# A change to a kernel

A Trainium2 kernel in raw Bass. Each change is traced through the code before it is run; then its result is given, and at the end why.

## The inputs

The reference program's inputs, by name, type and shape:

~~~text
L0_attn_x: float32 [4, 1024, 128]
L0_attn_weight_q: float32 [128, 128]
L0_attn_weight_k: float32 [128, 128]
L0_attn_weight_v: float32 [128, 128]
L0_attn_theta: float32 [128]
L0_ffn_w1_w: float32 [512, 128]
L0_ffn_w1_s: float32 [512]
L0_ffn_w2_w: float32 [512, 128]
L0_ffn_w2_s: float32 [512]
L0_ffn_h1_w: float32 [512, 512]
L0_ffn_h1_s: float32 [512]
L0_ffn_h2_w: float32 [512, 512]
L0_ffn_h2_s: float32 [512]
L0_ffn_w3_w: float32 [128, 512]
L0_ffn_w3_s: float32 [128]
L1_attn_W_in: float32 [128, 256]
L1_attn_b_in: float32 [256]
L1_attn_conv_w: float32 [128, 4]
L1_attn_conv_b: float32 [128]
L1_attn_W_x: float32 [128, 32]
L1_attn_b_x: float32 [32]
L1_attn_A_log: float32 [128, 16]
L1_attn_D_param: float32 [128]
L1_attn_W_out: float32 [128, 128]
L1_attn_b_out: float32 [128]
L1_ffn_w_router: float32 [128]
L1_ffn_W1: float32 [128, 512]
L1_ffn_b1: float32 [512]
L1_ffn_W2: float32 [512, 128]
L1_ffn_b2: float32 [128]
~~~

## The kernel

This version passes the check below. Parts that the changes do not touch are left out, as marked.

~~~python
from contextlib import ExitStack
import numpy as np
import concourse.bass as bass
from concourse import mybir
F32 = mybir.dt.float32
F32R = mybir.dt.float32r
BF16 = mybir.dt.bfloat16
I32 = mybir.dt.int32
ALU = mybir.AluOpType
ACT = mybir.ActivationFunctionType
P = 128
BATCH = 4
SEQ = 1024
HALF = 512
CH = SEQ // P
CPH = HALF // P
HID = 512
KT = HID // P
NSTATE = 16
DPG = P // NSTATE
NGRP = P // DPG
TAPS = 4
TOPK = SEQ // 2
GAMMA = 0.96875
EPS = 1e-5
TINY = 2.0 ** -126
UNITS = 2 * BATCH
COLS = {}
_at = 0
for _name, _n in [("w1_s", KT), ("w2_s", KT), ("h1_s", KT), ("h2_s", KT), ("w3_s", 1), ("theta", 1),
                  ("b_in", 2), ("conv_w", TAPS), ("conv_b", 1), ("D", 1), ("b_out", 1), ("b1", KT),
                  ("b2", 1), ("b_x", 2), ("A_log", NGRP), ("gamma_col", 1)]:
    COLS[_name] = slice(_at, _at + _n)
    _at += _n
NCOLS = _at
PERIODS = range(-1, UNITS + 1)
LEAD = NGRP // 2
NPLAIN = 3
NSTATES = 8
QUAD = 4
NBEATS = CH
NYNT = 2
def group_of(k):
    return k % QUAD * (NGRP // QUAD) + k // QUAD
def units(p):
    def within(t, first=0):
        return t if first <= t < UNITS else None
    return within(p - 2), within(p - 1), within(p), within(p + 1), within(p + 2, 1)
def scanned(p, s):
    u = p if s >= LEAD else p - 1
    return (u, (s - LEAD) % NGRP) if 0 <= u < UNITS else (None, None)
def after(p, s):
    return (p, s + 1) if s < NGRP - 1 else (p + 1, 0)
def slots(p):
    return range(NGRP if p < UNITS else LEAD + 3)
def chunk_at(u, pos):
    own = u % 2 * CPH
    return own + pos if pos < CPH else (own + pos) % CH
def compare_slots(u):
    return (-5, -4, -3, -2) + ((0, 0, 0, 0) if u == UNITS - 1 else (10, 10, 10, 10))
def rank_slots(u):
    return (1, 1, 1, 1, 1, 1, 1, 1) if u == UNITS - 1 else (5, 5, 7, 7, 12, 12, 12, 12)
def weights_slot(u):
    return 1 if u == UNITS - 1 else 12
def down_slots(u):
    return {UNITS - 1: (2, 2), UNITS - 2: (13, 13)}.get(u, (13, 14))
def update_slot(u):
    return {UNITS - 1: 3, UNITS - 2: 14}.get(u, 15)
L0_ACT = [("xnT", 0), ("q", 0)]
L0_DVE = [("scores", 0), ("outer", 0)]
L1_ACT = []
L1_DVE = []
# ... lines 73 to 96 left out
HIDDEN = [(k, t, m) for t in range(UNITS) for k in ("z", "h1", "h2") for m in range(KT)]
def done(order, job):
    return order.index(job) + 1
def program(nc, x_tok, x_feat, small, w_in0, h_w, w3T, retention_w, l1_w, w2_l1, conv_rows, decay_mask, gamma_row,
            identity, before_mask, spread, gather, out):
    with ExitStack() as ctx:
        def sb(name, shape, dt=F32):
            return ctx.enter_context(nc.sbuf_tensor(name, shape, dt))
        def ps(name, shape, dt=F32):
            return ctx.enter_context(nc.psum_tensor(name, shape, dt))
        def sem(name):
            return ctx.enter_context(nc.semaphore(name))
# ... lines 109 to 128 left out
        gat = sb("gat", [P, 2 * P // QUAD - DPG])
# ... lines 130 to 134 left out
        decay = sb("decay", [P, NGRP])
# ... lines 136 to 138 left out
        W_IN, W_B, W_C, W_R, W_OUT, W_1 = (lw[:, 0:2 * P], lw[:, 2 * P:3 * P], lw[:, 3 * P:4 * P],
                                           lw[:, 4 * P:5 * P], lw[:, 5 * P:6 * P], lw[:, 6 * P:])
        xt = sb("xt", [P, CH, P])
        xg = xt
        xr = sb("xr", [P, 2, SEQ])
# ... lines 144 to 164 left out
        A, B = (hidAh, hidAl), (hidBh, hidBl)
# ... lines 166 to 183 left out
        yg = Bt
        Ct = sb("Ct", [P, SEQ])
        gate = sb("gate", [P, SEQ])
        g1 = sb("g1", [P, SEQ])
        hs = sb("hs", [P, NSTATES, HALF])
        carry = sb("carry", [P, NGRP])
# ... lines 190 to 192 left out
        bank1a = ps("bank1a", [P, HALF])
        bank1d = ps("bank1d", [P, HALF])
        xbank = [ps(f"xbank{i}", [P, HALF]) for i in range(2)]
        ybank = ps("ybank", [P, HALF])
        x_tok_in = [sem(f"x_tok_in{i}") for i in range(2)]
        x_feat_in = [sem(f"x_feat_in{i}") for i in range(4)]
        stored = [sem(f"stored{i}") for i in range(4)]
# ... lines 200 to 242 left out
        l1_act_done = sem("l1_act_done")
        l1_dve_full = sem("l1_dve_full")
        l1_dve_done = sem("l1_dve_done")
# ... lines 246 to 257 left out
        ranked = sem("ranked")
        mod_ready = sem("mod_ready")
        g1_ready = sem("g1_ready")
        xs_full = sem("xs_full")
        xb_ready = sem("xb_ready")
        xs_done = sem("xs_done")
        carried = sem("carried")
        p_ready = sem("p_ready")
        y_full = sem("y_full")
        d_ready = sem("d_ready")
        yg_ready = sem("yg_ready")
        o_ready = sem("o_ready")
        NPARAM = 6
        NPARAM_L1 = 6
        hs_ = lambda t: slice(t % 2 * HALF, (t % 2 + 1) * HALF)
        ck = lambda c: slice(c * P, (c + 1) * P)
        chunks = lambda t: range(t % 2 * CPH, (t % 2 + 1) * CPH)
        cs_ = lambda t: slice(t % 2 * CPH, (t % 2 + 1) * CPH)
        x_of = lambda t: xr[:, t // 2 % 2, hs_(t)]
        step = lambda u, k: u * NGRP + k
        def scale(name, m=0):
            s = COLS[name].start + m
            return col[:, s:s + 1]
        raw_h = [fh[:].rearrange("p k t -> p (k t)"), hs[:, 0:KT].rearrange("p a t -> p (a t)")]
        raw_w12, raw_w3 = Bt[:], Ct[:, 0:KT * P]
        raw_spr = g1[:, 0:NGRP // 2 * P]
        raw_conv = gate[:, 0:TAPS * P].rearrange("p (k d) -> p k d", k=TAPS)
        FFN_WEIGHTS = [(raw_w12, w12h[:].rearrange("p a n -> p (a n)"), w12l[:].rearrange("p a n -> p (a n)"))]
        for i in range(2):
            FFN_WEIGHTS.append((raw_h[i], hTh[:, i].rearrange("p k n -> p (k n)"),
                                hTl[:, i].rearrange("p k n -> p (k n)")))
        FFN_WEIGHTS.append((raw_w3, w3h[:].rearrange("p k n -> p (k n)"), w3l[:].rearrange("p k n -> p (k n)")))
        block = ctx.enter_context(nc.Block())
        @block.sync
        def _(sp):
            def load_tok(t):
                if t >= 2:
                    sp.wait_ge(l0_dve_full, done(L0_DVE, ("outer", t - 2)))
                sp.dma_start(xt[:, cs_(t)], x_tok[t // 2][:, cs_(t)]).then_inc(x_tok_in[t % 2], 16)
            def load_feat(t):
                if t >= 4:
                    sp.wait_ge(stored[t % 4], t // 4 * 16)
                sp.dma_start(x_of(t), x_feat[t // 2][:, hs_(t)]).then_inc(x_feat_in[t % 4], 16)
            def store(t):
                sp.wait_ge(o_ready, t + 1)
                sp.dma_start(out[t // 2][:, hs_(t)], x_of(t)).then_inc(stored[t % 4], 16)
            load_tok(0)
            load_tok(1)
            sp.dma_start(ident[:], identity).then_inc(params, 16)
            sp.dma_start(col[:], small).then_inc(params, 16)
            sp.dma_start(w_qk, retention_w[:, 0:2]).then_inc(params, 16)
            sp.dma_start(w_v[:], retention_w[:, 2]).then_inc(params, 16)
            sp.dma_start(raw_w12, w_in0).then_inc(raw_loaded[0], 16)
            for i in range(2):
                sp.dma_start(raw_h[i], h_w[:, i]).then_inc(raw_loaded[1 + i], 16)
            sp.dma_start(raw_w3, w3T).then_inc(raw_loaded[3], 16)
            for t in range(4):
                load_feat(t)
            for t in range(2, 6):
                load_tok(t)
            store(0)
            load_feat(4)
            load_tok(6)
            store(1)
            load_feat(5)
            load_tok(7)
            store(2)
            load_feat(6)
            store(3)
            load_feat(7)
            for t in range(4, UNITS):
                store(t)
            for i in range(4):
                sp.wait_ge(stored[i], UNITS // 4 * 16)
        @block.gpsimd
        def _(pool):
            pool.memset(half_neg[:], -0.5).then_inc(consts_set, 1)
            pool.memset(mem[:, 0, :], 0.0).then_inc(consts_set, 1)
            pool.memset(ones[:], 1.0).then_inc(consts_set, 1)
            pool.memset(earlier[:, 0:HALF - P], 0.0).then_inc(earlier_ready, 1)
            pool.memset(earlier[:, HALF:], TINY).then_inc(earlier_ready, 1)
            def rstd_l0(t):
                c = cs_(t)
                pool.wait_ge(eps0, t + 1)
                pool.tensor_tensor(rstd0[:, c], ve0[:, c], half_neg[:, c], ALU.pow).then_inc(rstd0_ready, 1)
                pool.wait_ge(rstd0_ready, t + 1)
                pool.wait_ge(negmean0_ready, t + 1)
                pool.tensor_tensor(shift0[:, c], negmean0[:, c], rstd0[:, c], ALU.mult).then_inc(shift0_ready, 1)
            def rstd_l1(t):
                c = cs_(t)
                pool.wait_ge(eps1, t + 1)
                pool.tensor_tensor(rstd1[:, c], ve1[:, c], half_neg[:, c], ALU.pow).then_inc(rstd1_ready, 1)
                pool.wait_ge(rstd1_ready, t + 1)
                pool.wait_ge(negmean1_ready, t + 1)
                pool.tensor_tensor(shift1[:, c], negmean1[:, c], rstd1[:, c], ALU.mult).then_inc(shift1_ready, 1)
            def low_xn(t):
                pool.wait_ge(l0_act_done, done(L0_ACT, ("xnT", t)))
                pool.tensor_tensor(xnTl[:], xnT[:], xnTh[:, hs_(t)].bitcast(F32),
                                   ALU.subtract).then_inc(xn_low, 1)
            def scale_q(t):
                pool.wait_ge(l0_dve_full, done(L0_DVE, ("scores", t)))
                v = lambda a: a[:, hs_(t)].rearrange("p (c i) -> p c i", i=P)
                pool.tensor_tensor(v(qg), v(q), grow[:].rearrange("p (o i) -> p o i", o=1).broadcast_to([P, CPH, P]),
                                   ALU.mult).then_inc(qg_ready, 1)
            def low_hidden(kind, t, m):
                k = HIDDEN.index((kind, t, m))
                if kind == "z":
                    pool.wait_ge(z_high, t * KT + m + 1)
                else:
                    pool.wait_ge(l0_act_done, done(L0_ACT, (kind, t, m)))
                high, low = pair[kind, t % 2]
                pool.tensor_tensor(low[:, m, :], plain[:, k % NPLAIN, :], high[:, m, :].bitcast(F32),
                                   ALU.subtract).then_inc(hidden_low, 1)
            def add_residual(t):
                pool.wait_ge(l0_dve_done, done(L0_DVE, ("s", t)))
                pool.wait_ge(x_feat_in[t % 4], (t // 4 + 1) * 16)
                pool.tensor_tensor(x_of(t), x_of(t), g0[:, hs_(t)], ALU.add).then_inc(x1_ready, 1)
            def add_tokens(t):
                pool.wait_ge(l1_dve_done, done(L1_DVE, ("ffn", t)))
                pool.tensor_tensor(g1[:, hs_(t)], g1[:, hs_(t)], ynT[:, t % NYNT, :], ALU.add).then_inc(mod_ready, 1)
            def add_output(t):
                pool.wait_ge(l1_dve_done, done(L1_DVE, ("out", t)))
                pool.tensor_tensor(x_of(t), g1[:, hs_(t)], x_of(t), ALU.add).then_inc(o_ready, 1)
            def weigh_states(u, k):
                i = step(u, k)
                h = hs[:, i % NSTATES, :]
                if k == 0:
                    pool.wait_ge(l1_act_done, done(L1_ACT, ("C", u)))
                pool.wait_ge(xs_done, i + 1)
                if u % 2 == 0:
                    pool.tensor_copy(carry[:, k:k + 1], h[:, HALF - 1:HALF]).then_inc(carried, 1)
                    pool.wait_ge(carried, u // 2 * NGRP + k + 1)
                pool.tensor_tensor(h, h, Ct[:, hs_(u)], ALU.mult).then_inc(p_ready, 1)
            def slot(p, s):
                e, t, n, v, w = units(p)
                u, k = scanned(p, s)
                if n is not None and s == 0:
                    add_residual(n)
                if v is not None:
                    if 1 <= s < 1 + KT:
                        low_hidden("z", v, s - 1)
                    elif 6 <= s < 6 + KT:
                        low_hidden("h1", v, s - 6)
                if w is not None and s == 11:
                    low_xn(w)
                if v is not None and 11 <= s < 11 + KT:
                    low_hidden("h2", v, s - 11)
                if n is not None and s == 2:
                    rstd_l1(n)
                if w is not None and s == 8:
                    rstd_l0(w)
                if u is not None:
                    weigh_states(u, k)
                if v is not None and v > 0 and s == 5:
                    scale_q(v)
                if s == 4 and e is not None and e != UNITS - 2:
                    add_output(e)
                if t is not None and s == update_slot(t):
                    add_tokens(t)
                if t is not None and t >= UNITS - 2 and s == (9 if t == UNITS - 1 else 15):
                    add_output(t)
            pool.wait_ge(consts_set, 3)
            rstd_l0(0)
            for i in (1, 2):
                raw, high, low = FFN_WEIGHTS[i]
                pool.wait_ge(weight_high, i + 1)
                pool.tensor_tensor(low, raw, high.bitcast(F32), ALU.subtract).then_inc(weight_low_h, 1)
            low_xn(0)
            scale_q(0)
            pool.wait_ge(l1_params, 16 * NPARAM_L1)
            pool.tensor_scalar(earlier[:, HALF - P:HALF], tri, TINY, None, ALU.mult).then_inc(earlier_ready, 1)
            pool.tensor_tensor(w_conv[:], lw[:, 0:P].rearrange("p (o d) -> p o d", o=1).broadcast_to([P, TAPS, P]),
                               raw_conv, ALU.mult).then_inc(w_conv_ready, 1)
            for p in PERIODS:
                for s in slots(p):
                    slot(p, s)
        @block.scalar
        def _(act):
            act.dma_start(mask[:], decay_mask).then_inc(params, 16)
# ... lines 437 to 440 left out
            act.wait_ge(params, 16 * NPARAM)
            act.activation(theta1[:], col[:, COLS["theta"]], ACT.Exp, scale=0.0).then_inc(theta_ready, 1)
            act.activation(aexp[:], col[:, COLS["A_log"]], ACT.Exp).then_inc(aexp_ready, 1)
            act.wait_ge(aexp_ready, 1)
            act.activation(decay[:], aexp[:], ACT.Exp, scale=-1.0).then_inc(decay_ready, 1)
            def high_weights(i):
                raw, high, _ = FFN_WEIGHTS[i]
                act.wait_ge(raw_loaded[i], 16)
                act.activation(high, raw, ACT.Copy).then_inc(weight_high, 1)
            def full0(job):
                act.wait_ge(l0_act_full, done(L0_ACT, job))
                return bank0a[L0_ACT.index(job) % 2]
            def take1(job, out_ap, func=ACT.Copy, **kw):
                act.wait_ge(l1_act_full, done(L1_ACT, job))
                act.activation(out_ap, bank1a[:], func, **kw).then_inc(l1_act_done, 1)
            def plain_free(k):
                if k >= NPLAIN:
                    act.wait_ge(hidden_low, k - NPLAIN + 1)
            def hidden(kind, t, m):
                k = HIDDEN.index((kind, t, m))
                plain_free(k)
                bank = full0((kind, t, m))
                act.activation(plain[:, k % NPLAIN, :], bank[:], ACT.Gelu, scale=scale(kind + "_s", m))
                act.activation(pair[kind, t % 2][0][:, m, :], bank[:], ACT.Gelu,
                               scale=scale(kind + "_s", m)).then_inc(l0_act_done, 1)
            def z_silu(t, m):
                k = HIDDEN.index(("z", t, m))
                plain_free(k)
                bank = full0(("z1", t, m))
                act.activation(plain[:, k % NPLAIN, :], bank[:], ACT.Silu, scale=scale("w1_s", m)).then_inc(l0_act_done, 1)
            def z_round(t, m):
                k = HIDDEN.index(("z", t, m))
                if m % 2 == 0:
                    act.wait_ge(z2_done, t * 2 + m // 2 + 1)
                else:
                    act.wait_ge(l0_dve_done, done(L0_DVE, ("z2", t, m)))
                act.activation(pair["z", t % 2][0][:, m, :], plain[:, k % NPLAIN, :], ACT.Copy).then_inc(z_high, 1)
            def gate_l0(t):
                bank = full0(("w3", t))
                act.activation(g0[:, hs_(t)], bank[:], ACT.Silu, scale=scale("w3_s")).then_inc(l0_act_done, 1)
            def retention_in(t):
                bank = full0(("xnT", t))
                act.activation(xnT[:], bank[:], ACT.Copy)
                act.activation(xnTh[:, hs_(t)], bank[:], ACT.Copy).then_inc(l0_act_done, 1)
            def retention_q(t):
                bank = full0(("q", t))
                act.activation(q[:, hs_(t)], bank[:], ACT.Copy).then_inc(l0_act_done, 1)
            def take_u(t):
                bank = full0(("u", t))
                act.activation(u_sum[:, hs_(t)], bank[:], ACT.Copy).then_inc(l0_act_done, 1)
            def to_tokens(t):
                bank = full0(("tok", t))
                act.activation(yn[:].rearrange("p c d -> p (c d)"), bank[:], ACT.Copy).then_inc(l0_act_done, 1)
            def norm_l0(t):
                act.wait_ge(shift0_ready, t + 1)
                for c in chunks(t):
                    last = act.activation(xn[:, c, :], xt[:, c, :], ACT.Identity, bias=shift0[:, c:c + 1],
                                          scale=rstd0[:, c:c + 1])
                last.then_inc(xn_ready, 1)
                act.wait_ge(xn_ready, t + 1)
                act.activation(xg[:, cs_(t)], xn[:, cs_(t)], ACT.Copy, scale=scale("gamma_col")).then_inc(xg_ready, 1)
            def norm_l1(t):
                act.wait_ge(shift1_ready, t + 1)
                for j, c in enumerate(chunks(t)):
                    last = act.activation(yn[:, j, :], yn[:, j, :], ACT.Identity, bias=shift1[:, c:c + 1],
                                          scale=rstd1[:, c:c + 1])
                last.then_inc(yn_ready, 1)
            def take_scores(t):
                if t >= 2:
                    act.wait_ge(beats_ready, (t - 1) * CH)
                take1(("score", t), srow[:, hs_(t)])
            def score_columns(t):
                act.wait_ge(l1_act_full, done(L1_ACT, ("score_col", t)))
                act.activation(scol[:, t // 2 % 2, cs_(t)], bank1a[:].rearrange("p (c i) -> p c i", i=P)[:, :, 0],
                               ACT.Copy).then_inc(l1_act_done, 1)
            def sigmoid_half(b):
                act.wait_ge(l1_act_done, done(L1_ACT, ("score", 2 * b + 1)))
                if b > 0:
                    act.wait_ge(o_ready, 2 * b)
                act.activation(g1[:], srow[:], ACT.Tanh, scale=0.5).then_inc(tanh_ready, 1)
                act.wait_ge(tanh_ready, b + 1)
                act.activation(g1[:], g1[:], ACT.Copy, bias=0.5, scale=0.5).then_inc(sig_ready, 1)
            def take_gate(t):
                take1(("gate", t), gate[:, hs_(t)], ACT.Silu, bias=scale("b_in", 1))
            def convolved(t):
                if t == 0:
                    act.wait_ge(b_conv_step, 5)
                    act.wait_ge(w_conv_ready, 1)
                if t >= 2:
                    act.wait_ge(yg_ready, t - 1)
                take1(("conv", t), xc[:, hs_(t)], ACT.Silu, bias=b_conv[:, 0:1])
                act.wait_ge(l1_act_done, done(L1_ACT, ("conv", t)))
                for half in range(2):
                    rows = slice(half * P // 2, (half + 1) * P // 2)
                    last = act.activation(xpair[rows, half, hs_(t)], xc[rows, hs_(t)], ACT.Copy)
                last.then_inc(x_high, 1)
            def take_B(t):
                if t >= 2:
                    act.wait_ge(l1_dve_full, done(L1_DVE, ("out", t - 2)))
                take1(("B", t), Bt[:, hs_(t)], ACT.Identity, bias=scale("b_x", 0))
            def take_C(t):
                if t >= 2:
                    act.wait_ge(p_ready, step(t - 1, 0))
                take1(("C", t), Ct[:, hs_(t)], ACT.Identity, bias=scale("b_x", 1))
            def mod_up(t, m):
                bank = full0(("ffn", t, m))
                act.activation(fh[:, m, :], bank[:], ACT.Gelu_apprx_tanh, bias=scale("b1", m)).then_inc(l0_act_done, 1)
            def mod_gate(t):
                act.wait_ge(mod_ready, t + 1)
                act.activation(g1[:, hs_(t)], g1[:, hs_(t)], ACT.Silu).then_inc(g1_ready, 1)
            def slot(p, s):
                e, t, n, v, w = units(p)
# ... lines 553 to 624 left out
        def _(pe):
            def open0a(job):
                i = L0_ACT.index(job)
                if i >= 2:
                    pe.wait_ge(l0_act_done, i - 1)
                return bank0a[i % 2]
            def open0d(job):
                i = L0_DVE.index(job)
                if i >= 1:
                    pe.wait_ge(l0_dve_done, i)
                return bank0d
            def open1a(job):
                i = L1_ACT.index(job)
                if i >= 1:
                    pe.wait_ge(l1_act_done, i)
                return bank1a
            def open1d(job):
                i = L1_DVE.index(job)
                if i >= 1:
                    pe.wait_ge(l1_dve_done, i)
                return bank1d
            def retention_in(t):
                pe.wait_ge(xn_ready, t + 1)
                bank = open0a(("xnT", t))
                for j, c in enumerate(chunks(t)):
                    last = pe.transpose(bank[:, ck(j)], xn[:, c, :], ident[:])
                last.then_inc(l0_act_full, 1)
            def retention_q(t):
                bank = open0a(("q", t))
                pe.wait_ge(l0_act_done, done(L0_ACT, ("xnT", t)))
                pe.matmul(bank[:], qk[:], xnT[:], start=True, stop=True).then_inc(l0_act_full, 1)
            def scores(t):
                bank = open0d(("scores", t))
                pe.wait_ge(l0_act_done, done(L0_ACT, ("q", t)))
                for j, c in enumerate(chunks(t)):
                    last = pe.matmul(bank[:, ck(j)], xnT[:, ck(j)], q[:, ck(c)], start=True, stop=True)
                last.then_inc(l0_dve_full, 1)
            def outer(t):
                pe.wait_ge(xg_ready, t + 1)
                bank = open0d(("outer", t))
                for j, c in enumerate(chunks(t)):
                    last = pe.matmul(bank[:, ck(j)], xg[:, c, :], xn[:, c, :], start=True, stop=True)
                last.then_inc(l0_dve_full, 1)
            def retention_out(t):
                bank = open0a(("u", t))
                pe.wait_ge(qg_ready, t + 1)
                pe.wait_ge(l0_dve_done, done(L0_DVE, ("outer", t)))
                for j, c in enumerate(chunks(t)):
                    pe.matmul(bank[:, ck(j)], xn[:, c, :], sc[:, c, :], start=True, stop=False)
                    last = pe.matmul(bank[:, ck(j)], mem[:, c, :], qg[:, ck(c)], start=False, stop=True)
                last.then_inc(l0_act_full, 1)
            def value(t):
                bank = open0d(("s", t))
                pe.wait_ge(l0_act_done, done(L0_ACT, ("u", t)))
                pe.matmul(bank[:], w_v[:], u_sum[:, hs_(t)], start=True, stop=True).then_inc(l0_dve_full, 1)
            def rest(exact):
                def split_product(bank, terms, start=True, stop=True):
                    passes = []
                    for wh, wl, xh, xl in terms:
                        passes += [(wh, xh), (wh, xl)] if exact else [(wh, xh), (wh, xl), (wl, xh)]
                    for n, (w, x) in enumerate(passes):
                        last = pe.matmul(bank[:], w, x, start=(start and n == 0), stop=(stop and n == len(passes) - 1))
                    return last
                def z1(t, m):
                    pe.wait_ge(xn_low, t + 1)
                    bank = open0a(("z1", t, m))
                    split_product(bank, [(w12h[:, 0, ck(m)], w12l[:, 0, ck(m)], xnTh[:, hs_(t)],
                                          xnTl[:])]).then_inc(l0_act_full, 1)
                def z2(t, m):
                    pe.wait_ge(xn_low, t + 1)
                    if m % 2 == 0:
                        if m > 0:
                            pe.wait_ge(z2_done, t * 2 + m // 2)
                        elif t > 1:
                            pe.wait_ge(l1_act_done, done(L1_ACT, ("score_col", t - 2)))
                        bank = bank1a
                    else:
                        bank = open0d(("z2", t, m))
                    split_product(bank, [(w12h[:, 1, ck(m)], w12l[:, 1, ck(m)], xnTh[:, hs_(t)],
                                          xnTl[:])]).then_inc(z2_full if m % 2 == 0 else l0_dve_full, 1)
                def split_ready(kind, t, m):
                    pe.wait_ge(hidden_low, HIDDEN.index((kind, t, m)) + 1)
# ... lines 707 to 717 left out
                def ffn_out(t):
                    bank = open0a(("w3", t))
                    high, low = pair["h2", t % 2]
                    for kt in range(KT):
                        split_ready("h2", t, kt)
                        last = split_product(bank, [(w3h[:, kt, :], w3l[:, kt, :], high[:, kt, :], low[:, kt, :])],
                                             kt == 0, kt == KT - 1)
                    last.then_inc(l0_act_full, 1)
                def to_tokens(t):
                    bank = open0a(("tok", t))
                    pe.wait_ge(x1_ready, t + 1)
                    for j in range(CPH):
                        last = pe.transpose(bank[:, ck(j)], x_of(t)[:, ck(j)], ident[:])
                    last.then_inc(l0_act_full, 1)
                def norm_to_features(t):
                    bank = open1a(("xnT", t))
                    pe.wait_ge(z2_done, min(t + 2, UNITS) * 2)
                    pe.wait_ge(yn_ready, t + 1)
                    for j in range(CPH):
                        last = pe.transpose(bank[:, ck(j)], yn[:, j, :], ident[:])
                    last.then_inc(l1_act_full, 1)
                def project(job, t, w):
                    bank = open1a((job, t))
                    pe.wait_ge(l1_act_done, done(L1_ACT, ("xnT", t)))
                    pe.matmul(bank[:], w, ynT[:, t % NYNT, :], start=True, stop=True).then_inc(l1_act_full, 1)
                def convolve(t, taps):
                    if TAPS - 1 in taps:
                        open1a(("conv", t))
                        pe.wait_ge(l1_act_done, done(L1_ACT, ("xnT", t)))
                        if t == 0:
                            pe.wait_ge(w_conv_ready, 1)
# ... lines 749 to 760 left out
                def project_x(job, t, w):
                    bank = open1a((job, t))
                    pe.wait_ge(l1_act_done, done(L1_ACT, ("conv", t)))
                    pe.matmul(bank[:], w, xc[:, hs_(t)], start=True, stop=True).then_inc(l1_act_full, 1)
                def score_column(t):
                    bank = open1a(("score_col", t))
                    pe.wait_ge(l1_act_done, done(L1_ACT, ("score", t)))
                    for j, c in enumerate(chunks(t)):
                        last = pe.transpose(bank[:, ck(j)], srow[:, ck(c)], ident[:])
                    last.then_inc(l1_act_full, 1)
                def rank(u, pos):
                    r = u * CH + pos
                    if pos == 0:
                        open1d(("rank", u))
                    pe.wait_ge(beats_ready, r + 1)
                    pe.matmul(bank1d[:], ones[:], beats[:, r % NBEATS, :], start=(pos == 0),
                              stop=(pos == CH - 1)).then_inc(l1_dve_full if pos == CH - 1 else ranked, 1)
                def mod_up(t, m):
                    bank = open0a(("ffn", t, m))
                    pe.wait_ge(l1_act_done, done(L1_ACT, ("xnT", t)))
                    pe.matmul(bank[:], W_1[:, ck(m)], ynT[:, t % NYNT, :], start=True, stop=True).then_inc(l0_act_full, 1)
                def mod_down(t, tiles):
                    if 0 in tiles:
                        open1d(("ffn", t))
                        pe.wait_ge(l0_act_done, done(L0_ACT, ("ffn", t, KT - 1)))
                    for kt in tiles:
                        last = pe.matmul(bank1d[:], w2l[:, kt, :], fh[:, kt, :], start=(kt == 0), stop=(kt == KT - 1))
                    if KT - 1 in tiles:
                        last.then_inc(l1_dve_full, 1)
                def spread_x(u, k):
                    i = step(u, k)
                    half, at = divmod(group_of(k), NGRP // 2)
                    if k == 0:
                        pe.wait_ge(x_low, u + 1)
                    if i >= 2:
                        pe.wait_ge(xs_done, i - 1)
                    pe.matmul(xbank[i % 2][:], spr[:, at, :], xpair[:, half, hs_(u)], start=True,
                              stop=True).then_inc(xs_full, 1)
                def gather_y(u, quad):
                    if quad == 0 and u > 0:
                        pe.wait_ge(yg_ready, u)
                    pe.wait_ge(p_ready, step(u, QUAD * (quad + 1)))
                    if quad == 0:
                        pe.wait_ge(d_ready, 1)
                        pe.matmul(ybank[:], d_diag[:], xc[:, hs_(u)], start=True, stop=False)
                    at = P // QUAD - DPG * (quad + 1)
                    for j in range(QUAD):
                        rows = slice(j * P // QUAD, (j + 1) * P // QUAD)
                        pe.matmul(ybank[rows, :], gat[:, at:at + P // QUAD], hs[:, step(u, QUAD * quad + j) % NSTATES, :],
                                  start=False, stop=(quad == NGRP // QUAD - 1)).then_inc(y_full, 1)
                def project_out(t):
                    bank = open1d(("out", t))
                    pe.wait_ge(yg_ready, t + 1)
                    pe.matmul(bank[:], W_OUT, yg[:, hs_(t)], start=True, stop=True).then_inc(l1_dve_full, 1)
                def slot(p, s):
                    e, t, n, v, w = units(p)
                    u, k = scanned(p, s)
                    u_next, k_next = scanned(*after(p, s))
                    if u_next is not None:
                        spread_x(u_next, k_next)
                    if t is not None:
                        for pos in range(CH):
                            if rank_slots(t)[pos] == s:
                                rank(t, pos)
                    if v is not None and s < KT:
                        z1(v, s)
                    if s == 1 and t is not None:
                        gather_y(t, 1)
                    if v is not None and s < KT:
# ... lines 830 to 858 left out
                        elif s == 7:
                            project("score", n, W_R)
                        elif s == 8:
                            score_column(n)
                    if s == 8 and t is not None:
                        gather_y(t, 3)
                    if v is not None and s == 9:
                        retention_out(v)
                    if t is not None:
                        for i in range(2):
                            if down_slots(t)[i] == s:
                                mod_down(t, (2 * i, 2 * i + 1))
                    if v is not None and 10 <= s < 10 + KT:
                        hidden("h2", v, s - 10)
                    if w is not None and s == 10:
                        retention_in(w)
                    if s == 12 and n is not None:
                        gather_y(n, 0)
                    if t is not None and t >= UNITS - 2 and s == (9 if t == UNITS - 1 else 15):
                        project_out(t)
                    if n is not None and s >= 14:
                        mod_up(n, 2 * (s - 14))
                        mod_up(n, 2 * (s - 14) + 1)
                    if v is not None and s == 15:
                        ffn_out(v)
                        value(v)
                for p in PERIODS:
                    for s in slots(p):
                        slot(p, s)
            pe.wait_ge(wk_ready, 1)
            pe.matmul(bank0d[:, 0:P], w_qk[:, 0, :], wk_th, start=True, stop=True).then_inc(qk_full, 1)
            pe.wait_ge(qk_ready, 1)
            retention_in(0)
            retention_q(0)
            scores(0)
            outer(0)
            pe.wait_ge(consts_set, 3)
            pe.wait_ge(l1_params, 16 * NPARAM_L1)
            pe.wait_ge(inexact_ready, 1)
            pe.matmul(bank1a[:, 0:len(FFN_WEIGHTS)], ones[:], inexact_b[:], start=True, stop=True).then_inc(inexact_full, 1)
            pe.wait_ge(inexact_known, 1)
            has_low = pe.value_load(inexact_i[0:1, 0:1], min_val=0, max_val=P * len(FFN_WEIGHTS))
# ... lines 901 to 905 left out
        def _(dve):
            def full0(job):
                dve.wait_ge(l0_dve_full, done(L0_DVE, job))
            def full1(job):
                dve.wait_ge(l1_dve_full, done(L1_DVE, job))
            def stats_l0(t):
                dve.wait_ge(x_tok_in[t % 2], (t // 2 + 1) * 16)
# ... lines 913 to 921 left out
                dve.wait_ge(aggr0, t + 1)
                dve.tensor_scalar(ve0[:, c], mv0[:, c, 1], EPS, None, ALU.add).then_inc(eps0, 1)
                dve.tensor_scalar(negmean0[:, c], mv0[:, c, 0], -1.0, None, ALU.mult).then_inc(negmean0_ready, 1)
            def mask_scores(t):
                full0(("scores", t))
                dve.tensor_tensor(sc[:, cs_(t), :], bank0d[:].rearrange("p (c i) -> p c i", i=P),
                                  mask[:].rearrange("p (o i) -> p o i", o=1).broadcast_to([P, CPH, P]),
                                  ALU.mult).then_inc(l0_dve_done, 1)
            def memory(t):
                steps = [(j, c) for j, c in enumerate(chunks(t)) if c < CH - 1]
                full0(("outer", t))
                for j, c in steps:
                    if j > 0:
                        dve.wait_ge(mem_step, t // 2 * (CH - 3) + (c if c < CPH else c - 1))
                    elif c > 0:
                        dve.wait_ge(l0_dve_done, done(L0_DVE, ("outer", t - 1)))
                    last = dve.scalar_tensor_tensor(mem[:, c + 1, :], mem[:, c, :], GAMMA ** P, bank0d[:, ck(j)],
                                                    ALU.mult, ALU.add)
                    last.then_inc(l0_dve_done if (j, c) == steps[-1] else mem_step, 1)
            def z_product(t, m):
                k = HIDDEN.index(("z", t, m))
                if m % 2 == 0:
                    dve.wait_ge(z2_full, t * 2 + m // 2 + 1)
                else:
                    full0(("z2", t, m))
                dve.wait_ge(l0_act_done, done(L0_ACT, ("z1", t, m)))
                dve.scalar_tensor_tensor(plain[:, k % NPLAIN, :], (bank1a if m % 2 == 0 else bank0d)[:],
                                         scale("w2_s", m), plain[:, k % NPLAIN, :],
                                         ALU.mult, ALU.mult).then_inc(z2_done if m % 2 == 0 else l0_dve_done, 1)
            def residual_l0(t):
                full0(("s", t))
                dve.wait_ge(l0_act_done, done(L0_ACT, ("w3", t)))
                dve.tensor_tensor(g0[:, hs_(t)], bank0d[:], g0[:, hs_(t)], ALU.mult).then_inc(l0_dve_done, 1)
            def stats_l1(t):
                dve.wait_ge(l0_act_done, done(L0_ACT, ("tok", t)))
# ... lines 957 to 965 left out
                dve.wait_ge(aggr1, t + 1)
                dve.tensor_scalar(ve1[:, c], mv1[:, c, 1], EPS, None, ALU.add).then_inc(eps1, 1)
                dve.tensor_scalar(negmean1[:, c], mv1[:, c, 0], -1.0, None, ALU.mult).then_inc(negmean1_ready, 1)
            def conv_biases():
                dve.tensor_scalar(b_taps[:], col[:, COLS["conv_w"]], scale("b_in"), -1.0, ALU.mult,
                                  ALU.mult).then_inc(b_conv_step, 1)
                dve.wait_ge(b_conv_step, 1)
                dve.tensor_copy(b_edge[:, 2:3], b_taps[:, 0:1]).then_inc(b_conv_step, 1)
                dve.wait_ge(b_conv_step, 2)
                for k in (1, 2):
                    dve.tensor_tensor(b_edge[:, 2 - k:3 - k], b_edge[:, 3 - k:4 - k], b_taps[:, k:k + 1],
                                      ALU.add).then_inc(b_conv_step, 1)
                    dve.wait_ge(b_conv_step, 2 + k)
                dve.tensor_tensor(b_taps[:, 3:4], b_edge[:, 0:1], b_taps[:, 3:4], ALU.add).then_inc(b_taps_summed, 1)
                dve.wait_ge(b_taps_summed, 1)
                dve.tensor_tensor(b_conv[:], scale("conv_b"), b_taps[:, 3:4], ALU.subtract).then_inc(b_conv_step, 1)
            def low_x(t):
                dve.wait_ge(x_high, t + 1)
                for half in range(2):
                    rows = slice(half * P // 2, (half + 1) * P // 2)
                    other = slice((1 - half) * P // 2, (2 - half) * P // 2)
                    last = dve.tensor_tensor(xpair[other, half, hs_(t)], xc[rows, hs_(t)],
                                             xpair[rows, half, hs_(t)].bitcast(F32), ALU.subtract)
                last.then_inc(x_low, 1)
            def compare(u, pos):
                r, c = u * CH + pos, chunk_at(u, pos)
                dve.wait_ge(l1_act_done, done(L1_ACT, ("score_col", u // 2 * 2 + c // CPH)))
                if u > 0 and pos < CH - 1:
                    dve.wait_ge(ranked, (u - 1) * (CH - 1) + pos + 1)
                elif u > 0:
                    full1(("rank", u - 1))
                s_i = scol[:, u // 2 % 2, c:c + 1]
                row = srow[:, hs_(u)]
                bt = beats[:, r % NBEATS, :]
                j = c - u % 2 * CPH
                if not 0 <= j < CPH:
                    dve.tensor_scalar(bt, row, s_i, None, ALU.is_le if j < 0 else ALU.is_lt).then_inc(beats_ready, 1)
                    return
                if r == 0:
                    dve.wait_ge(earlier_ready, 3)
                at = HALF - P - j * P
                dve.scalar_tensor_tensor(bt, row, s_i, earlier[:, at:at + HALF],
                                         ALU.subtract, ALU.is_lt).then_inc(beats_ready, 1)
            def token_weights(t):
                dve.wait_ge(sig_ready, t // 2 + 1)
                full1(("rank", t))
                dve.scalar_tensor_tensor(g1[:, hs_(t)], bank1d[:], float(TOPK), g1[:, hs_(t)],
                                         ALU.is_lt, ALU.mult).then_inc(l1_dve_done, 1)
            def mod_update(t):
                full1(("ffn", t))
                dve.wait_ge(l1_dve_done, done(L1_DVE, ("rank", t)))
                dve.scalar_tensor_tensor(g1[:, hs_(t)], bank1d[:], scale("b2"), g1[:, hs_(t)],
                                         ALU.add, ALU.mult).then_inc(l1_dve_done, 1)
            def times_b(u, k):
                i = step(u, k)
                if k == 0:
                    dve.wait_ge(l1_act_done, done(L1_ACT, ("B", u)))
                dve.wait_ge(xs_full, i + 1)
                dve.tensor_tensor(xbank[i % 2][:], xbank[i % 2][:], Bt[:, hs_(u)], ALU.mult).then_inc(xb_ready, 1)
            def scan(u, k):
                i = step(u, k)
                gr = group_of(k)
                if i >= NSTATES:
                    dve.wait_ge(y_full, i - NSTATES + 1)
                if u % 2 == 1:
                    dve.wait_ge(carried, u // 2 * NGRP + k + 1)
                dve.wait_ge(xb_ready, i + 1)
                dve.tensor_tensor_scan(hs[:, i % NSTATES, :], decay[:, gr:gr + 1].broadcast_to([P, HALF]), xbank[i % 2][:],
                                       0.0 if u % 2 == 0 else carry[:, k:k + 1], ALU.mult, ALU.add).then_inc(xs_done, 1)
            def gate_y(t):
                dve.wait_ge(y_full, step(t + 1, 0))
                dve.wait_ge(l1_act_done, done(L1_ACT, ("gate", t)))
                dve.tensor_tensor(yg[:, hs_(t)], ybank[:], gate[:, hs_(t)], ALU.mult).then_inc(yg_ready, 1)
            def output(t):
                full1(("out", t))
                dve.wait_ge(g1_ready, t + 1)
                dve.scalar_tensor_tensor(g1[:, hs_(t)], bank1d[:], scale("b_out"), g1[:, hs_(t)],
                                         ALU.add, ALU.mult).then_inc(l1_dve_done, 1)
            def slot(p, s):
                e, t, n, v, w = units(p)
                u, k = scanned(p, s)
                if u is not None:
                    times_b(u, k)
                if n is not None:
                    if s == 0:
                        residual_l0(n)
                    elif s == 2:
                        stats_l1(n)
                    elif s == 6:
                        low_x(n)
                if u is not None:
                    scan(u, k)
                if s == 4 and e is not None and e != UNITS - 2:
                    output(e)
                if v is not None and s < KT:
                    z_product(v, s)
                if v is not None and v > 0:
                    if s == 2:
                        mask_scores(v)
                    elif s == 4:
                        memory(v)
                if t is not None:
                    for pos in range(CH):
                        if compare_slots(t)[pos] == s:
                            compare(t, pos)
                    if s == weights_slot(t):
                        token_weights(t)
                    if s == (8 if t == UNITS - 1 else 9):
                        gate_y(t)
                    if s == update_slot(t):
                        mod_update(t)
                    if t >= UNITS - 2 and s == (9 if t == UNITS - 1 else 15):
                        output(t)
                if n is not None:
                    for pos in range(CPH):
                        if compare_slots(n)[pos] + NGRP == s:
                            compare(n, pos)
                if w is not None:
                    if s == 7:
                        stats_l0(w)
            dve.wait_ge(consts_set, 3)
            stats_l0(0)
            dve.wait_ge(params, 16 * NPARAM)
            dve.wait_ge(theta_ready, 1)
            dve.tensor_scalar(wk_th, w_qk[:, 1, :], theta1[:, 0:1], theta1[:, 0:1], ALU.mult, ALU.mult).then_inc(wk_ready, 1)
            dve.wait_ge(qk_full, 1)
            dve.tensor_copy(qk[:], bank0d[:, 0:P]).then_inc(qk_ready, 1)
            def low_weights(i):
                raw, high, low = FFN_WEIGHTS[i]
                if i in (1, 2):
                    dve.wait_ge(weight_low_h, i)
                else:
                    dve.wait_ge(weight_high, i + 1)
                    dve.tensor_tensor(low, raw, high.bitcast(F32), ALU.subtract).then_inc(weight_low, 1)
                    dve.wait_ge(weight_low, 1 if i == 0 else 2)
                dve.tensor_reduce(inexact[:, i:i + 1], low.bitcast(F32), mybir.AxisListType.X, ALU.max,
                                  apply_absolute_value=True).then_inc(inexact_step, 1)
            low_weights(0)
            mask_scores(0)
# ... lines 1105 to 1109 left out
            dve.wait_ge(inexact_full, 1)
            dve.tensor_reduce(inexact[:, 0:1], bank1a[:, 0:len(FFN_WEIGHTS)], mybir.AxisListType.X, ALU.add).then_inc(inexact_step, 1)
            dve.wait_ge(inexact_step, len(FFN_WEIGHTS) + 1)
            dve.tensor_copy(inexact_i[:], inexact[:, 0:1]).then_inc(inexact_known, 1)
# ... lines 1114 to 1128 left out
        for part in range(2):
# ... lines 1130 to 1136 left out
def kernel(**inputs):
# ... lines 1138 to 1142 left out
    def columns(v):
        return v.reshape(-1, P).T
    def k_tiles(w):
        return w.reshape(-1, P, w.shape[1]).transpose(1, 0, 2)
# ... lines 1147 to 1171 left out
    for name, value in arrays.items():
        arrays[name] = np.ascontiguousarray(value)
        aps[name] = nc.dram_tensor(name, arrays[name].shape, mybir.dt.from_np(arrays[name].dtype),
                                   kind="ExternalInput").ap()
    out = nc.dram_tensor("out", (BATCH, P, SEQ), F32, kind="ExternalOutput").ap()
# ... lines 1177 to 1180 left out
~~~

## The check

Each version is built for the chip and then run in the instruction-level simulator with its race detector on. The run must end, and the outputs must be finite and agree with the reference within bounds. A version can fail by a data race, a semaphore race, a deadlock, NaN or inf, wrong values, a read of memory that it has not written, or a refusal by the build. The simulator fills memory that was never written with NaN and refuses most reads of bytes that still belong to an earlier tile.

## Change 1, to the kernel above

~~~diff
--- before.py
+++ after.py
@@ -25,6 +25,7 @@
 EPS = 1e-5
 TINY = 2.0 ** -126
 UNITS = 2 * BATCH
+LAST = UNITS * NGRP - 1
 COLS = {}
 _at = 0
 for _name, _n in [("w1_s", KT), ("w2_s", KT), ("h1_s", KT), ("h2_s", KT), ("w3_s", 1), ("theta", 1),
@@ -273,6 +274,8 @@
         ck = lambda c: slice(c * P, (c + 1) * P)
         chunks = lambda t: range(t % 2 * CPH, (t % 2 + 1) * CPH)
         cs_ = lambda t: slice(t % 2 * CPH, (t % 2 + 1) * CPH)
+        quarter = lambda h: slice(HALF + h * HALF // 2, HALF + (h + 1) * HALF // 2)
+        half_of = lambda h: slice(h * HALF // 2, (h + 1) * HALF // 2)
         x_of = lambda t: xr[:, t // 2 % 2, hs_(t)]
         step = lambda u, k: u * NGRP + k
         def scale(name, m=0):
@@ -325,10 +328,13 @@
             load_feat(6)
             store(3)
             load_feat(7)
-            for t in range(4, UNITS):
+            for t in range(4, UNITS - 1):
                 store(t)
+            for h in range(2):
+                sp.wait_ge(o_ready, UNITS + h)
+                sp.dma_start(out[BATCH - 1][:, quarter(h)], xr[:, (BATCH - 1) % 2, quarter(h)]).then_inc(stored[3], 16)
             for i in range(4):
-                sp.wait_ge(stored[i], UNITS // 4 * 16)
+                sp.wait_ge(stored[i], UNITS // 4 * 16 + (16 if i == 3 else 0))
         @block.gpsimd
         def _(pool):
             pool.memset(half_neg[:], -0.5).then_inc(consts_set, 1)
@@ -384,6 +390,12 @@
                 if k == 0:
                     pool.wait_ge(l1_act_done, done(L1_ACT, ("C", u)))
                 pool.wait_ge(xs_done, i + 1)
+                if i == LAST:
+                    for part in range(2):
+                        pool.wait_ge(xs_done, i + 1 + part)
+                        pool.tensor_tensor(h[:, half_of(part)], h[:, half_of(part)], Ct[:, quarter(part)],
+                                           ALU.mult).then_inc(p_ready, 1)
+                    return
                 if u % 2 == 0:
                     pool.tensor_copy(carry[:, k:k + 1], h[:, HALF - 1:HALF]).then_inc(carried, 1)
                     pool.wait_ge(carried, u // 2 * NGRP + k + 1)
@@ -414,8 +426,8 @@
                     add_output(e)
                 if t is not None and s == update_slot(t):
                     add_tokens(t)
-                if t is not None and t >= UNITS - 2 and s == (9 if t == UNITS - 1 else 15):
-                    add_output(t)
+                if e == UNITS - 2 and s == 0:
+                    add_output(e)
             pool.wait_ge(consts_set, 3)
             rstd_l0(0)
             for i in (1, 2):
@@ -799,15 +811,28 @@
                 def gather_y(u, quad):
                     if quad == 0 and u > 0:
                         pe.wait_ge(yg_ready, u)
-                    pe.wait_ge(p_ready, step(u, QUAD * (quad + 1)))
+                    pe.wait_ge(p_ready, min(step(u, QUAD * (quad + 1)), LAST))
                     if quad == 0:
                         pe.wait_ge(d_ready, 1)
                         pe.matmul(ybank[:], d_diag[:], xc[:, hs_(u)], start=True, stop=False)
                     at = P // QUAD - DPG * (quad + 1)
-                    for j in range(QUAD):
+                    last_quad = step(u, QUAD * (quad + 1)) - 1 == LAST
+                    for j in range(QUAD - 1 if last_quad else QUAD):
                         rows = slice(j * P // QUAD, (j + 1) * P // QUAD)
                         pe.matmul(ybank[rows, :], gat[:, at:at + P // QUAD], hs[:, step(u, QUAD * quad + j) % NSTATES, :],
                                   start=False, stop=(quad == NGRP // QUAD - 1)).then_inc(y_full, 1)
+                    if last_quad:
+                        rows = slice((QUAD - 1) * P // QUAD, P)
+                        for part in range(2):
+                            pe.wait_ge(p_ready, LAST + 1 + part)
+                            pe.matmul(ybank[rows, half_of(part)], gat[:, at:at + P // QUAD],
+                                      hs[:, LAST % NSTATES, half_of(part)], start=False, stop=True).then_inc(y_full, 1)
+                def project_last():
+                    open1d(("out", UNITS - 1))
+                    for part in range(2):
+                        pe.wait_ge(yg_ready, UNITS + part)
+                        pe.matmul(bank1d[:, half_of(part)], W_OUT, yg[:, quarter(part)], start=True,
+                                  stop=True).then_inc(l1_dve_full, 1)
                 def project_out(t):
                     bank = open1d(("out", t))
                     pe.wait_ge(yg_ready, t + 1)
@@ -874,8 +899,10 @@
                         retention_in(w)
                     if s == 12 and n is not None:
                         gather_y(n, 0)
-                    if t is not None and t >= UNITS - 2 and s == (9 if t == UNITS - 1 else 15):
+                    if t == UNITS - 2 and s == 15:
                         project_out(t)
+                    if t == UNITS - 1 and s == 9:
+                        project_last()
                     if n is not None and s >= 14:
                         mod_up(n, 2 * (s - 14))
                         mod_up(n, 2 * (s - 14) + 1)
@@ -1030,12 +1057,39 @@
                 if u % 2 == 1:
                     dve.wait_ge(carried, u // 2 * NGRP + k + 1)
                 dve.wait_ge(xb_ready, i + 1)
+                if i == LAST:
+                    state = hs[:, i % NSTATES, :]
+                    for part in range(2):
+                        first = carry[:, k:k + 1]
+                        if part == 1:
+                            dve.wait_ge(xs_done, i + 1)
+                            first = state[:, HALF // 2 - 1:HALF // 2]
+                        dve.tensor_tensor_scan(state[:, half_of(part)], decay[:, gr:gr + 1].broadcast_to([P, HALF // 2]),
+                                               xbank[i % 2][:, half_of(part)], first, ALU.mult,
+                                               ALU.add).then_inc(xs_done, 1)
+                    return
                 dve.tensor_tensor_scan(hs[:, i % NSTATES, :], decay[:, gr:gr + 1].broadcast_to([P, HALF]), xbank[i % 2][:],
                                        0.0 if u % 2 == 0 else carry[:, k:k + 1], ALU.mult, ALU.add).then_inc(xs_done, 1)
             def gate_y(t):
                 dve.wait_ge(y_full, step(t + 1, 0))
                 dve.wait_ge(l1_act_done, done(L1_ACT, ("gate", t)))
                 dve.tensor_tensor(yg[:, hs_(t)], ybank[:], gate[:, hs_(t)], ALU.mult).then_inc(yg_ready, 1)
+            def finish_last():
+                t = UNITS - 1
+                dve.wait_ge(l1_act_done, done(L1_ACT, ("gate", t)))
+                for part in range(2):
+                    dve.wait_ge(y_full, LAST + 1 + part)
+                    dve.tensor_tensor(yg[:, quarter(part)], ybank[:, half_of(part)], gate[:, quarter(part)],
+                                      ALU.mult).then_inc(yg_ready, 1)
+                dve.wait_ge(g1_ready, t + 1)
+                for part in range(2):
+                    dve.wait_ge(l1_dve_full, done(L1_DVE, ("out", t)) + part)
+                    dve.scalar_tensor_tensor(g1[:, quarter(part)], bank1d[:, half_of(part)], scale("b_out"),
+                                             g1[:, quarter(part)], ALU.add, ALU.mult).then_inc(l1_dve_done, 1)
+                    dve.wait_ge(l1_dve_done, done(L1_DVE, ("out", t)) + part)
+                    dve.wait_ge(o_ready, t)
+                    x_half = xr[:, (BATCH - 1) % 2, quarter(part)]
+                    dve.tensor_tensor(x_half, g1[:, quarter(part)], x_half, ALU.add).then_inc(o_ready, 1)
             def output(t):
                 full1(("out", t))
                 dve.wait_ge(g1_ready, t + 1)
@@ -1070,12 +1124,14 @@
                             compare(t, pos)
                     if s == weights_slot(t):
                         token_weights(t)
-                    if s == (8 if t == UNITS - 1 else 9):
+                    if t == UNITS - 1 and s == 8:
+                        finish_last()
+                    elif t < UNITS - 1 and s == 9:
                         gate_y(t)
                     if s == update_slot(t):
                         mod_update(t)
-                    if t >= UNITS - 2 and s == (9 if t == UNITS - 1 else 15):
-                        output(t)
+                    if t == UNITS - 1 and s == 0:
+                        output(e)
                 if n is not None:
                     for pos in range(CPH):
                         if compare_slots(n)[pos] + NGRP == s:
~~~

### Trace

1. Hunks in order.
- `LAST = UNITS * NGRP - 1` = 127.
- `quarter(h)` gives columns 512+256h to 768+256h; `half_of(h)` gives 256h to 256h+256.
- SP: the store of unit 7 becomes two DMAs on `stored[3]` behind `o_ready` 8 and 9; the final wait on `stored[3]` is 48.
- Pool `weigh_states`: step 127 becomes two in-place products on `h`, each incrementing `p_ready`.
- Pool `slot`: `add_output(6)` moves to period 8, slot 0; `add_output(7)` goes.
- PE `gather_y`: the last wait is capped at 127, and the last state's matmul is split in two column halves of `ybank`. New `project_last` writes `bank1d` in two halves.
- DVE `scan`: step 127 becomes two scans, the second seeded from the first one's last column.
- DVE `finish_last`: gate, output and residual add in halves. `output(6)` moves to period 8, slot 0.

2. Store counts. Is the tail of `stored[3]` right? Unit 3 gives 16 and the two new DMAs give 32, so 48 in all, and `UNITS // 4 * 16 + 16` = 48. Both DMAs share a semaphore in flight, but only the full total is awaited. `load_feat(7)` waits for 16 before either is issued. The source `xr[:, 1, quarter(h)]` is `x_of(7)`, as 7//2%2 = 1 and `hs_(7)` starts at 512. Closed.

3. `o_ready` now has two incrementing engines. Pool makes seven increments, for units 0 to 6. DVE has `dve.wait_ge(o_ready, t)` with t = 7 before its first, so the eighth and ninth follow all of Pool's. SP's waits for 1 to 7 can be met only by Pool's increments. Closed by that wait.

4. Does moving `output(6)` deadlock or reorder `bank1d`? Period 7 has t = 6: the feed-forward update is at slot 14, then PE issues `project_out(6)` at slot 15. Period 8, slot 0: DVE runs step (7,8), then compares for unit 7, positions 4 to 7, then `output(6)`. Those compares need `ranked` up to 6*7+7 = 49 and the full ("rank", 6), all issued by PE in period 7, slots up to 12. PE's `rank(7, 0)` is at slot 1 and its `open1d` waits for DVE's previous completion, which is `output(6)` at slot 0. `token_weights(7)` comes at slot 1, so the order out 6, rank 7, ffn 7 holds. Pool's `weigh_states(7, 8)` at slot 0 needs only DVE's scan, issued before `output(6)`. ACT's `slot` is left out, but its `mod_gate(6)` is unchanged and is now needed later than before. No cycle appears.

5. Counts of step 127, met at period 8, slot 7 (u = 7, k = 15). Previous steps leave `xs_done` = 127 and `p_ready` = 127. The scans raise `xs_done` to 128 and 129; Pool's products raise `p_ready` to 128 and 129. `gather_y(7, 3)` computes min(128, 127) = 127, then handles states 124, 125 and 126, raising `y_full` to 127. Its last two matmuls wait for `p_ready` 128 and 129 and raise `y_full` to 128 and 129. `finish_last` waits for exactly those. For every other quad the cap changes nothing, since its largest value is 124. The counts agree.

6. Who touches the first half of the last state once `xs_done` reaches 128? The slot is 127 % 8 = 7. DVE, part 0, writes `state[:, 0:256]` with `.then_inc(xs_done, 1)`. DVE, part 1, then runs
`dve.wait_ge(xs_done, i + 1)` and takes `first = state[:, HALF // 2 - 1:HALF // 2]`, which is column 255 of slot 7. The wait for 128 makes the seed visible from DVE's own earlier write, so that same-engine dependency is covered.

7. Pool at the same value runs `pool.wait_ge(xs_done, i + 1 + part)` with part 0, again 128, then `pool.tensor_tensor(h[:, half_of(part)], h[:, half_of(part)], Ct[:, quarter(part)], ALU.mult)`. Here `h` is `hs[:, 7, :]`, the same slot, and `half_of(0)` is columns 0 to 255. Pool therefore writes column 255 while DVE's second scan reads it.
Does anything hold Pool back? Its next wait, 129, stands after this product. Does anything hold DVE back? Its waits for `xb_ready` and `carried` were satisfied before part 0, and it never waits on `p_ready` here. Both instructions are released by the same increment, so nothing orders them in either direction. If Pool wins, the seed is the state times C and the second half is wrong. The unsplit code had no such pair: Pool's product followed the whole scan, and the carry for even units was copied out by Pool itself before the product. This is an unordered SBUF read and write of one column on all partitions.

8. Could the shared DVE and Pool SBUF port serve as an order? It decides access in issue order and gives no dependency. It does not close step 7.

9. `ybank` in `finish_last`. After `y_full` 128, DVE reads `ybank[:, 0:256]` on all partitions. PE's last matmul writes `ybank[96:128, 256:512]` after `p_ready` 129, which does not depend on DVE's read. The PSUM page of the Trainium skill says that two engines on one bank and quadrant collide even at disjoint columns. Quadrant 3 is shared here, and nothing separates the two.

10. `bank1d` in `project_last`. PE issues part 1 once `yg_ready` is 9. DVE has raised it to 9 before waiting for `l1_dve_full`, and then reads `bank1d[:, 0:256]` after part 0's matmul alone. PE may be writing columns 256 to 511 of the same bank: another unordered pair on one bank. The second `start=True` clears written bits but not data, and part 0 is already complete, so its values are not lost by the flag.

11. Rest of `finish_last`. `l1_dve_full` is awaited at done and done+1, matching PE's two increments. `g1` is reread only after `l1_dve_done` at done and done+1, so the DVE dependency is covered. `x_half` holds the residual sum, which Pool wrote before its later `o_ready` increments. ACT's `g1_ready` 8 needs Pool's `add_tokens(7)` at slot 3, before slot 8. The DVE operands are legal: one PSUM tensor at most in each instruction, and the seed is one column per partition, as `carry` is.

12. Weighing. Counts, store split and moved output hold, and no deadlock or build fault shows. The earliest fault is at step 127: Pool's in-place product over columns 0 to 255 against the second scan's seed read of column 255, both released by `xs_done` 128. The missing order exists on every schedule. The bank overlaps on `ybank` and `bank1d` come later and are of the same class. Wrong values would be only a timing-dependent consequence; the forecast is a data race reported first.

Verdict before the run: it fails with a data race (chance of passing: 3 in 100).

### Result

The version failed with a data race.

~~~text
RaceCondition: Single-core race (core 0)
WRITE(hs) without proper synchronization with prior op READ(hs) which is DVE instruction #636, but this WRITE is only synchronized with DVE instructions through #635.
Prior Instruction I-8264 : DVE TensorScalarPtr wait:S[xs_done]>=128 out=[dt.float32@hs_set+3840:[[4096, 128], [1, 256]]] in=[dt.float32@decay_set+15:[[16, 128], [0, 256]], dt.float32@hs_set+3839:[[4096, 128], [1, 1]], dt.float32@xbank1_set+256:[[512, 128], [1, 256]]] op0=AluOpType.mult reverse0=False op1=AluOpType.add reverse1=False apply_transpose=False is_tensor_scalar_addr=False is_scalar_tensor_tensor=True is_tensor_tensor_scan=True negate_second_output=False  update:S[xs_done]++1
Current Instruction I-873 :  PL TensorTensor wait:S[xs_done]>=128 out=[dt.float32@hs_set+3584:[[4096, 128], [1, 256]]] in=[dt.float32@hs_set+3584:[[4096, 128], [1, 256]], dt.float32@Ct_set+512:[[1024, 128], [1, 256]]] op=AluOpType.mult  update:S[p_ready]++1
~~~

## Why change 1 failed

Another version passed the same check. Against the failing version:

~~~diff
--- before.py
+++ after.py
@@ -26,6 +26,7 @@
 TINY = 2.0 ** -126
 UNITS = 2 * BATCH
 LAST = UNITS * NGRP - 1
+MIDDLE = HALF // 2 - 1
 COLS = {}
 _at = 0
 for _name, _n in [("w1_s", KT), ("w2_s", KT), ("h1_s", KT), ("h2_s", KT), ("w3_s", 1), ("theta", 1),
@@ -274,8 +275,8 @@
         ck = lambda c: slice(c * P, (c + 1) * P)
         chunks = lambda t: range(t % 2 * CPH, (t % 2 + 1) * CPH)
         cs_ = lambda t: slice(t % 2 * CPH, (t % 2 + 1) * CPH)
-        quarter = lambda h: slice(HALF + h * HALF // 2, HALF + (h + 1) * HALF // 2)
-        half_of = lambda h: slice(h * HALF // 2, (h + 1) * HALF // 2)
+        half_of = lambda h: slice(h * MIDDLE, MIDDLE + h * (HALF - MIDDLE))
+        quarter = lambda h: slice(HALF + h * MIDDLE, HALF + MIDDLE + h * (HALF - MIDDLE))
         x_of = lambda t: xr[:, t // 2 % 2, hs_(t)]
         step = lambda u, k: u * NGRP + k
         def scale(name, m=0):
@@ -826,12 +827,13 @@
                         for part in range(2):
                             pe.wait_ge(p_ready, LAST + 1 + part)
                             pe.matmul(ybank[rows, half_of(part)], gat[:, at:at + P // QUAD],
-                                      hs[:, LAST % NSTATES, half_of(part)], start=False, stop=True).then_inc(y_full, 1)
+                                      hs[:, LAST % NSTATES, half_of(part)], start=False, stop=(part == 1)).then_inc(y_full, 1)
                 def project_last():
                     open1d(("out", UNITS - 1))
+                    pe.wait_ge(l1_act_done, done(L1_ACT, ("score_col", UNITS - 1)))
                     for part in range(2):
                         pe.wait_ge(yg_ready, UNITS + part)
-                        pe.matmul(bank1d[:, half_of(part)], W_OUT, yg[:, quarter(part)], start=True,
+                        pe.matmul((bank1d, bank1a)[part][:, half_of(part)], W_OUT, yg[:, quarter(part)], start=True,
                                   stop=True).then_inc(l1_dve_full, 1)
                 def project_out(t):
                     bank = open1d(("out", t))
@@ -1063,10 +1065,10 @@
                         first = carry[:, k:k + 1]
                         if part == 1:
                             dve.wait_ge(xs_done, i + 1)
-                            first = state[:, HALF // 2 - 1:HALF // 2]
-                        dve.tensor_tensor_scan(state[:, half_of(part)], decay[:, gr:gr + 1].broadcast_to([P, HALF // 2]),
-                                               xbank[i % 2][:, half_of(part)], first, ALU.mult,
-                                               ALU.add).then_inc(xs_done, 1)
+                            first = state[:, MIDDLE:MIDDLE + 1]
+                        at = slice(part * (MIDDLE + 1), (part + 1) * (MIDDLE + 1))
+                        dve.tensor_tensor_scan(state[:, at], decay[:, gr:gr + 1].broadcast_to([P, MIDDLE + 1]),
+                                               xbank[i % 2][:, at], first, ALU.mult, ALU.add).then_inc(xs_done, 1)
                     return
                 dve.tensor_tensor_scan(hs[:, i % NSTATES, :], decay[:, gr:gr + 1].broadcast_to([P, HALF]), xbank[i % 2][:],
                                        0.0 if u % 2 == 0 else carry[:, k:k + 1], ALU.mult, ALU.add).then_inc(xs_done, 1)
@@ -1077,14 +1079,14 @@
             def finish_last():
                 t = UNITS - 1
                 dve.wait_ge(l1_act_done, done(L1_ACT, ("gate", t)))
+                dve.wait_ge(y_full, LAST + 2)
                 for part in range(2):
-                    dve.wait_ge(y_full, LAST + 1 + part)
                     dve.tensor_tensor(yg[:, quarter(part)], ybank[:, half_of(part)], gate[:, quarter(part)],
                                       ALU.mult).then_inc(yg_ready, 1)
                 dve.wait_ge(g1_ready, t + 1)
                 for part in range(2):
                     dve.wait_ge(l1_dve_full, done(L1_DVE, ("out", t)) + part)
-                    dve.scalar_tensor_tensor(g1[:, quarter(part)], bank1d[:, half_of(part)], scale("b_out"),
+                    dve.scalar_tensor_tensor(g1[:, quarter(part)], (bank1d, bank1a)[part][:, half_of(part)], scale("b_out"),
                                              g1[:, quarter(part)], ALU.add, ALU.mult).then_inc(l1_dve_done, 1)
                     dve.wait_ge(l1_dve_done, done(L1_DVE, ("out", t)) + part)
                     dve.wait_ge(o_ready, t)
~~~

The first scan of step 127 raises `xs_done` to 128. Two instructions wait for that value. DVE's second scan takes `first = state[:, HALF // 2 - 1:HALF // 2]`, column 255 of slot 7: 7 * 512 + 255 = 3839, the message's seed operand. Pool's product for part 0 writes `h[:, half_of(part)]`, columns 0 to 255, which are 3584 to 3839. They share column 255, and neither waits for the other. The checker knows Pool to be ordered behind DVE only through #635, likely the first scan; #636 is the second.

The rule comes from the code and the message: a wait for 128 orders Pool behind what raised it, not behind another reader released by it. In the unsplit kernel one scan finished before Pool's product, so this seed read did not exist.

With `MIDDLE` = 255, the new `half_of(0)` is columns 0 to 254. The scans still split at 256 through `at`, and the seed is still column 255. Pool touches it only in part 1, after `xs_done` 129, when the second scan is complete. That is a cure.

A chip can be harmed: if Pool's store lands first, the seed is the state times C and the last half is wrong. Column 255 is the last of Pool's 256, so DVE may usually read first; not run.

The trace in hindsight. The forecast was right. Steps 6 and 7 decided it, with the slot, the column and the shared 128 as the message gives them. The result bears out step 7's finding that nothing orders the two engines; step 8's dismissal of the port as an order agrees with it. Step 4 rests partly on left-out lines: the order inside `L1_DVE` and ACT's `slot`; the passing version keeps that move and ended.

Steps 9 and 10 named bank overlaps that the message does not report. The passing version has neither: `dve.wait_ge(y_full, LAST + 2)` stands before both reads of `ybank`, and `(bank1d, bank1a)[part]` puts the output halves in different banks. By the PSUM page both overlaps would be real on the chip; not run.

To carry over. When one producer's work is split and the second part is seeded from the first part's last column, check whether a consumer released by the first part's increment overwrites that column in place. Check PSUM handoffs in halves by bank and quadrant, not by column.
